# A change to a kernel

A Trainium2 kernel in Tile for eight cores. Each change is traced through the code before it is run; then its result is given, and at the end why.

## The inputs

From the reference program:

~~~python
kernel_name = 'mk_cond_seq_d1_seqx_r2_45b632'
~~~

The reference program's inputs, by name, type and shape, before any split over the cores:

~~~text
x: bfloat16 [2, 2048, 512]
cond_1024: bfloat16 [2, 512]
L0_cond_Wqkv: bfloat16 [512, 1536]
L0_cond_Wproj: bfloat16 [512, 512]
L0_cond_bproj: bfloat16 [512]
L0_cond_W1: bfloat16 [512, 2048]
L0_cond_b1: bfloat16 [2048]
L0_cond_W2: bfloat16 [2048, 512]
L0_cond_b2: bfloat16 [512]
L0_cond_g1: bfloat16 [512]
L0_cond_be1: bfloat16 [512]
L0_cond_g2: bfloat16 [512]
L0_cond_be2: bfloat16 [512]
L0_cond_Wada: bfloat16 [512, 3072]
L0_cond_bada: bfloat16 [3072]
~~~

## The kernel

This version passes the check below.

~~~python
from contextlib import ExitStack
import concourse.bass as bass
from concourse import mybir
from concourse.kernels.custom_comms.operand import DstId, remote_transfer
from concourse.libnrt import TRN2_NUM_CORES_PER_NODE, PhysicalAddress, get_dma_mask_from_physical, logical_to_physical_core_id
BF = mybir.dt.bfloat16
F32 = mybir.dt.float32
I32 = mybir.dt.int32
ALU = mybir.AluOpType
ACTF = mybir.ActivationFunctionType
ENG = mybir.EngineType
GROUPS = [list(range(8))]
D = 512
T = 2048
SCALE = 32.0 ** -0.5
NP = 6
ROW_SUM = (1e-26, 1e30)
def input_shard_spec():
    return {"x": (None, None, None)}
def gather_plan(node_parity):
    phys = [logical_to_physical_core_id(lg, node_parity, trn_type="TRN2") for lg in range(TRN2_NUM_CORES_PER_NODE)]
    plan = {}
    for lg, ph in enumerate(phys):
        root = phys[lg - lg % 8]
        plan[ph] = (lg % 8, root, get_dma_mask_from_physical(ph, root))
    arrivals = {}
    for rank, root, mask in plan.values():
        arrivals[root] = arrivals.get(root, 0) + bin(mask).count("1")
    return plan, arrivals
LAT = 0.2
class Model:
    def __init__(self, **start):
        self.t = start
        self.bank_free = [0.0, 0.0]
        self.bank_open = [False, False]
        self.tasks = []
    def op(self, eng, dur, ready=0.0):
        self.t[eng] = max(self.t[eng], ready) + dur
        return self.t[eng] + LAT
    def pe(self, n, cols, ready=0.0):
        return self.op("PE", n * (cols / 2073 + 0.016), ready)
    def bank(self, n=2):
        free = [f for f, o in zip(self.bank_free[:n], self.bank_open) if not o]
        return min(free) if free else None
    def take(self, n=2):
        i = min((f, -i, i) for i, (f, o) in enumerate(zip(self.bank_free[:n], self.bank_open)) if not o)[2]
        self.bank_open[i] = True
        return i
    def give(self, i, at):
        self.bank_open[i] = False
        self.bank_free[i] = at
    def add(self, rank, gen):
        task = [rank, gen, next(gen, None)]
        if task[2]:
            self.tasks.append(task)
            self.tasks.sort(key=lambda e: e[0])
    def advance(self, task):
        task[2] = next(task[1], None)
        if task[2] is None:
            self.tasks.remove(task)
    def has_work(self):
        for task in self.tasks:
            r = task[2][0]()
            if task[0] >= 10 and task[2][1] and r is not None and r <= self.t["PE"] + 0.5:
                return True
        return False
    def run(self, warm_up, hurry, until=lambda: False):
        while self.tasks and not until():
            now = self.t["PE"]
            pick, later, near = None, None, None
            limit = hurry()
            for task in self.tasks:
                ready, cost, eng = task[2]
                r = ready()
                if r is None:
                    continue
                if cost == 0:
                    if r <= now + 0.1 and (eng is None or self.t[eng] <= now + 0.3):
                        pick = task
                        break
                elif r <= now + 0.05:
                    if task[0] < 10 or limit is None or now + cost <= limit:
                        pick = task
                        break
                    near = near or task
                    continue
                if later is None or r < later[0]:
                    later = (r, task)
            if pick is None:
                if later is None and near is None:
                    raise RuntimeError("the schedule is stuck")
                if later is None:
                    pick = near
                else:
                    idle = min(later[0] - now - 0.1, 0.6)
                    if idle > 0.35:
                        warm_up(int(idle / 0.27))
                        self.t["PE"] = now + 0.27 * int(idle / 0.27)
                        continue
                    pick = later[1]
            self.advance(pick)
def kernel(tc, ins, outs):
    nc = tc.nc
    x, cond = ins["x"], ins["cond_1024"]
    Wqkv, Wproj, bproj = ins["L0_cond_Wqkv"], ins["L0_cond_Wproj"], ins["L0_cond_bproj"]
    W1, b1, W2, b2 = ins["L0_cond_W1"], ins["L0_cond_b1"], ins["L0_cond_W2"], ins["L0_cond_b2"]
    g1, be1, g2, be2 = ins["L0_cond_g1"], ins["L0_cond_be1"], ins["L0_cond_g2"], ins["L0_cond_be2"]
    Wada, bada = ins["L0_cond_Wada"], ins["L0_cond_bada"]
    out = outs[0]
    pid = nc.partition_id()
    bsel = nc.snap(nc.s_assert_within(pid >> 2, 0, 1))
    hg = nc.snap(nc.s_assert_within(pid & 3, 0, 3))
    with ExitStack() as es:
        cst = es.enter_context(tc.sbuf_pool(name="cst", bufs=1))
        wk = es.enter_context(tc.sbuf_pool(name="wk", bufs=2))
        ppool = es.enter_context(tc.sbuf_pool(name="pp", bufs=NP))
        ps_av = es.enter_context(tc.psum_pool(name="ps_av", bufs=1))
        ps_g = es.enter_context(tc.psum_pool(name="ps_g", bufs=1))
        M = Model(PE=22.5, ACT=22.0, DVE=23.5, POOL=23.5)
        n_g = [0]
        def g_tile(shape, dtype, name, i=None):
            if i is None:
                n_g[0] += 1
                i = n_g[0] % 2
            if i > 1:
                t = spare[i // 2 - 1][:, i % 2, :]
                return t if len(shape) == 2 else t.rearrange("p (a b) -> p a b", a=shape[1])
            return ps_g.tile(shape, dtype, name=name, tag=f"g{i}")
        spare = []
        rows = cst.tile([24, 128], BF, name="rows")
        r4 = lambda ap: ap.rearrange("(k c) -> k c", c=128)
        xb = cst.tile([128, 16, D], BF, name="xb")
        xv = x.rearrange("b (n p) f -> b p n f", p=128)[bass.ds(bsel, 1)].rearrange("b p n f -> (b p) n f")
        wada = cst.tile([128, 4, 1024], BF, name="wada", tag="early")
        wadb = cst.tile([128, 4, 2048], BF, name="wadb", tag="big")
        wadav = Wada.rearrange("(k p) n -> p k n", p=128)
        wq = cst.tile([128, 4, 3, 128], BF, name="wq")
        wqv = Wqkv.rearrange("(k p) (j h c) -> p k j h c", p=128, j=3, c=128)
        nc.sync.dma_start(out=xb[:, 0:4, :], in_=xv[:, 0:4, :])
        nc.sync.dma_start(out=wada[:, :, 0:512], in_=wadav[:, :, 0:512])
        nc.scalar.dma_start(out=rows[0:8, :], in_=cond.rearrange("b (k c) -> (b k) c", c=128))
        nc.scalar.dma_start(out=rows[8:16, :], in_=r4(bada[0:1024]))
        nc.scalar.dma_start(out=rows[16:20, :], in_=r4(g1))
        nc.scalar.dma_start(out=rows[20:24, :], in_=r4(be1))
        nc.scalar.preload_act_table_set("natural_log_exp_and_others")
        nc.sync.dma_start(out=wada[:, :, 512:1024], in_=wadav[:, :, 512:1024])
        for j in (1, 0, 2):
            nc.sync.dma_start(out=wq[:, :, j, :], in_=wqv[:, :, j, bass.ds(hg, 1), :].rearrange("p k h c -> p k (h c)"))
        nc.sync.dma_start(out=xb[:, 4:8, :], in_=xv[:, 4:8, :])
        for c in range(2, 4):
            nc.sync.dma_start(out=xb[:, 4 * c:4 * c + 4, :], in_=xv[:, 4 * c:4 * c + 4, :])
        nc.sync.dma_start(out=wadb[:], in_=wadav[:, :, 1024:3072])
        b1r = cst.tile([16, 128], BF, name="b1r")
        nc.sync.dma_start(out=b1r[:], in_=r4(b1))
        vecs = cst.tile([128, 8, D], BF, name="vecs")
        nc.sync.dma_start(out=vecs[:, 0:4, :], in_=bada[1024:3072].rearrange("(o n f) -> o n f", o=1, f=D).broadcast_to([128, 4, D]))
        for i, v in enumerate((bproj, b2, g2, be2)):
            nc.sync.dma_start(out=vecs[:, 4 + i, :], in_=v.rearrange("(o f) -> o f", o=1).broadcast_to([128, D]))
        xr = cst.tile([128, 4, D], BF, name="xr")
        for b in range(2):
            src = x[b].rearrange("(q s a) f -> s a q f", q=4, s=8)[bass.ds(pid, 1)].rearrange("s a q f -> (s a) q f")
            nc.sync.dma_start(out=xr[64 * b:64 * b + 64], in_=src)
        wp = cst.tile([128, 4, D], BF, name="wp")
        nc.sync.dma_start(out=wp[:], in_=Wproj.rearrange("(k p) n -> p k n", p=128))
        w1 = cst.tile([128, 4, 2048], BF, name="w1")
        w2 = cst.tile([128, 16, D], BF, name="w2")
        ident = cst.tile([128, 128], BF, name="ident")
        nc.gpsimd.memset(ident[:], 0.0)
        nc.gpsimd.affine_select(out=ident[:], in_=ident[:], pattern=[[-1, 128]], compare_op=ALU.not_equal, fill=1.0, base=0, channel_multiplier=1)
        cap = cst.tile([128, 4, 128], BF, name="cap")
        nc.gpsimd.memset(cap[:], 3e38)
        nc.gpsimd.affine_select(out=cap[:], in_=cap[:], pattern=[[0, 4], [1, 128]], compare_op=ALU.is_ge, fill=0.0, base=0, channel_multiplier=-1)
        vv = cst.tile([128, 16, 4, 33], BF, name="vv")
        nc.gpsimd.memset(vv[:, :, :, 32:33], 1.0)
        epsc = cst.tile([128, 1], F32, name="epsc")
        nc.vector.memset(epsc[:], 1e-5)
        ones = cst.tile([128, 1], BF, name="ones")
        nc.vector.memset(ones[:], 1.0)
        mhalf = cst.tile([128, 4], F32, name="mhalf")
        nc.gpsimd.memset(mhalf[:], -0.5)
        zero = cst.tile([128, 512], BF, name="zero")
        nc.vector.memset(zero[:], 0.0)
        es.enter_context(tc.manual_schedule(engines={ENG.PE, ENG.Activation, ENG.DVE, ENG.Pool, ENG.SP}))
        def warm_up(n):
            free = M.bank()
            if free is None:
                return
            i = M.take()
            M.give(i, free)
            warm = g_tile([128, 512], F32, "warm", i)
            for _ in range(n):
                nc.tensor.matmul(warm[:], lhsT=zero[:, 0:128], rhs=zero[:], start=True, stop=True)
        def ln_stats(src, st):
            for i, t in enumerate(src):
                nc.vector.bn_stats(st[0][:, i, :], t)
            for i, t in enumerate(src):
                nc.vector.bn_aggr(st[1][:, i, :], st[0][:, i, :])
        def ln_rstd(st, act=False):
            if act:
                nc.scalar.activation(st[2][:], st[1][:, :, 1], ACTF.Ln, bias=epsc[:])
                nc.scalar.activation(st[2][:], st[2][:], ACTF.Exp, scale=-0.5)
                return
            nc.gpsimd.tensor_scalar(st[2][:], st[1][:, :, 1], 1e-5, None, op0=ALU.add)
            nc.gpsimd.tensor_tensor(st[2][:], st[2][:], mhalf[:, 0:st[2].shape[1]], ALU.pow)
        def ln_shift(st):
            nc.vector.scalar_tensor_tensor(st[3][:], st[1][:, :, 0], -1.0, st[2][:], ALU.mult, ALU.mult)
        def ln_tiles(n):
            return [wk.tile([128, n, 6], F32, name=f"st{n}"), wk.tile([128, n, 2], F32, name=f"mv{n}"),
                    wk.tile([128, n], F32, name=f"rs{n}"), wk.tile([128, n], F32, name=f"nm{n}")]
        def normalise(c, st, tiles):
            for i in tiles:
                nc.vector.tensor_scalar(xb[:, 4 * c + i, :], xb[:, 4 * c + i, :], st[2][:, i:i + 1], st[3][:, i:i + 1], op0=ALU.mult, op1=ALU.add)
        def part(st, lo, hi):
            return [t[:, lo:hi] for t in st]
        qT = cst.tile([128, T], BF, name="qT")
        kT = cst.tile([128, T], BF, name="kT")
        warm_up(4)
        tp = g_tile([128, 24], BF, "tp")
        nc.tensor.transpose(tp[:], rows[:], ident[0:24, 0:24])
        warm_up(9)
        cols = cst.tile([128, 24], F32, name="cols")
        nc.vector.tensor_copy(cols[:], tp[:])
        sgm = cst.tile([128, 8], F32, name="sgm")
        nc.vector.tensor_scalar(sgm[:], cols[:, 0:8], -80.0, None, op0=ALU.max)
        nc.scalar.activation(sgm[:], sgm[:], ACTF.Exp, scale=-1.0)
        nc.vector.tensor_scalar(sgm[:], sgm[:], 1.0, None, op0=ALU.add)
        nc.vector.reciprocal(sgm[:], sgm[:])
        sil = cst.tile([128, 2, 4], BF, name="sil")
        nc.vector.tensor_tensor(sil[:].rearrange("p b k -> p (b k)"), cols[:, 0:8], sgm[:], ALU.mult)
        st0 = ln_tiles(4)
        for lo in (0, 2):
            ln_stats([xb[:, lo + i, :] for i in range(2)], part(st0, lo, lo + 2))
            ln_rstd(part(st0, lo, lo + 2), act=True)
        for lo in (0, 2):
            ln_shift(part(st0, lo, lo + 2))
            normalise(0, st0, (lo,))
            i = lo + 1
            nc.scalar.activation(xb[:, i, :], xb[:, i, :], ACTF.Identity, scale=st0[2][:, i:i + 1], bias=st0[3][:, i:i + 1])
        mps = g_tile([128, 8, 2], F32, "mps")
        for ct in range(8):
            for k in range(4):
                nc.tensor.matmul(mps[:, ct, :], lhsT=wada[:, k, 128 * ct:128 * ct + 128], rhs=sil[:, :, k], start=(k == 0), stop=(k == 3))
        moda = cst.tile([128, 8], F32, name="moda")
        nc.vector.tensor_tensor(moda[:], mps[:, :, bass.ds(bsel, 1)].rearrange("p c o -> p (c o)"), cols[:, 8:16], ALU.add)
        G1 = cst.tile([128, 4], F32, name="G1")
        S1 = cst.tile([128, 4], F32, name="S1")
        nc.vector.scalar_tensor_tensor(G1[:], moda[:, 4:8], 1.0, cols[:, 16:20], ALU.add, ALU.mult)
        nc.vector.scalar_tensor_tensor(S1[:], moda[:, 4:8], 1.0, cols[:, 20:24], ALU.add, ALU.mult)
        nc.vector.tensor_tensor(S1[:], S1[:], moda[:, 0:4], ALU.add)
        xmT0 = wk.tile([128, 4, 512], BF, name="xmT")
        def modulate(c, dst, ct, t_ps):
            if c < 2 and ct % 2:
                nc.scalar.activation(dst, t_ps, ACTF.Identity, scale=G1[:, ct:ct + 1], bias=S1[:, ct:ct + 1])
            else:
                nc.vector.tensor_scalar(dst, t_ps, G1[:, ct:ct + 1], S1[:, ct:ct + 1], op0=ALU.mult, op1=ALU.add)
        with tc.psum_pool(name="ps_t", bufs=1) as ps_t:
            t4 = [ps_t.tile([128, 512], BF, name=f"t4{ct}") for ct in range(4)]
            for i in range(4):
                for ct in range(4):
                    nc.tensor.transpose(t4[ct][:, 128 * i:128 * i + 128], xb[:, i, 128 * ct:128 * ct + 128], ident[:])
            for ct in range(4):
                modulate(0, xmT0[:, ct, :], ct, t4[ct][:])
        ps_s = es.enter_context(tc.psum_pool(name="ps_s", bufs=1))
        pk = g_tile([128, 512], F32, "pk")
        pq = g_tile([128, 512], F32, "pq")
        for k in range(4):
            nc.tensor.matmul(pk[:], lhsT=wq[:, k, 1, :], rhs=xmT0[:, k, :], start=(k == 0), stop=(k == 3))
            nc.tensor.matmul(pq[:], lhsT=wq[:, k, 0, :], rhs=xmT0[:, k, :], start=(k == 0), stop=(k == 3))
        st1 = ln_tiles(4)
        ln_stats([xb[:, 4 + i, :] for i in range(2)], part(st1, 0, 2))
        nc.scalar.activation(kT[:, 0:512], pk[:], ACTF.Copy)
        nc.vector.tensor_copy(qT[:, 0:512], pq[:])
        ln_rstd(part(st1, 0, 2), act=True)
        ln_stats([xb[:, 6 + i, :] for i in range(2)], part(st1, 2, 4))
        ln_shift(part(st1, 0, 2))
        normalise(1, st1, (0, 1))
        at = {}
        def when(*keys):
            def ready():
                return max((at[k] for k in keys), default=0.0) if all(k in at for k in keys) else None
            return ready
        def with_bank(*keys):
            def ready():
                r, f = when(*keys)(), M.bank()
                return None if r is None or f is None else max(r, f)
            return ready
        def any_bank(*keys):
            def ready():
                r, f = when(*keys)(), M.bank(6)
                return None if r is None or f is None else max(r, f)
            return ready
        def now():
            return 0.0
        at["loaded"] = 0.0
        def v_proj(c, xmT):
            yield with_bank(("xm", c)), 0.26, None
            g = M.take()
            p = g_tile([128, 4, 128], F32, "v_ps", g)
            for i in range(4):
                if i:
                    yield now, 0.26, None
                for k in range(4):
                    nc.tensor.matmul(p[:, i, :], lhsT=xmT[:, k, 128 * i:128 * i + 128], rhs=wq[:, k, 2, :], start=(k == 0), stop=(k == 3))
                e = M.pe(4, 128)
            nc.vector.tensor_copy(vv[:, 4 * c:4 * c + 4, :, 0:32], p[:].rearrange("p t (h d) -> p t h d", h=4))
            at["v", c] = M.op("DVE", 0.6, e)
            M.give(g, at["v", c])
        def prep(c, arrival):
            at["x", c] = arrival
            st = ln_tiles(4)
            for lo in (0, 2):
                for i in (lo, lo + 1):
                    yield when(("x", c), ("n", 1) if c == 2 else ("q", 2)), 0, "DVE"
                    nc.vector.bn_stats(st[0][:, i, :], xb[:, 4 * c + i, :])
                    M.op("DVE", 0.6)
                for i in (lo, lo + 1):
                    nc.vector.bn_aggr(st[1][:, i, :], st[0][:, i, :])
                e = M.op("DVE", 0.2)
            ln_rstd(st)
            at["rstd", c] = M.op("POOL", 1.1, e)
            yield when(("rstd", c)), 0, "DVE"
            ln_shift(st)
            e = M.op("DVE", 0.2)
            for i in range(4):
                eng, name, dur = (nc.vector, "DVE", 0.33)
                eng.tensor_scalar(xb[:, 4 * c + i, :], xb[:, 4 * c + i, :], st[2][:, i:i + 1], st[3][:, i:i + 1], op0=ALU.mult, op1=ALU.add)
                e = M.op(name, dur, e)
            at["n", c] = e
        silr = cst.tile([128, 4, 2, 64], BF, name="silr")
        def prep1():
            yield now, 0, None
            ln_rstd(part(st1, 2, 4), act=True)
            e = M.op("ACT", 0.5)
            at["rstd", 1] = e
            yield when(("rstd", 1)), 0, None
            ln_shift(part(st1, 2, 4))
            normalise(1, st1, (2, 3))
            at["n", 1] = M.op("DVE", 0.8, e)
            nc.vector.tensor_copy(silr[:], sil[:].rearrange("p b (k o) -> p k b o", o=1).to_broadcast([128, 4, 2, 64]))
            M.op("DVE", 0.35)
        def evacuate(dst, src, e):
            if M.t["ACT"] < M.t["DVE"]:
                nc.scalar.activation(dst, src, ACTF.Copy)
                return M.op("ACT", 0.5, e)
            nc.vector.tensor_copy(dst, src)
            return M.op("DVE", 0.6, e)
        def qkv(c):
            xmT = None
            for cc in (0, 2):
                yield with_bank(("n", c)), 0.26, None
                if xmT is None:
                    xmT = wk.tile([128, 4, 512], BF, name="xmT")
                g = M.take()
                t_ps = g_tile([128, 2, 512], BF, "t_ps2", g)
                for ct in (cc, cc + 1):
                    if ct > cc:
                        yield now, 0.26, None
                    for i in range(4):
                        nc.tensor.transpose(t_ps[:, ct - cc, 128 * i:128 * i + 128], xb[:, 4 * c + i, 128 * ct:128 * ct + 128], ident[:])
                    e = M.pe(4, 128)
                for ct in (cc, cc + 1):
                    modulate(c, xmT[:, ct, :], ct, t_ps[:, ct - cc, :])
                    e = M.op("ACT" if c < 2 and ct % 2 else "DVE", 0.66 if c < 2 and ct % 2 else 0.46, e)
                M.give(g, e)
            at["xm", c] = e
            for j, dst in ((1, kT), (0, qT)):
                yield with_bank(("xm", c)), 0.26, None
                g = M.take()
                p = g_tile([128, 512], F32, "qk_ps", g)
                for k in range(4):
                    if k:
                        yield now, 0.26, None
                    nc.tensor.matmul(p[:], lhsT=wq[:, k, j, :], rhs=xmT[:, k, :], start=(k == 0), stop=(k == 3))
                    e = M.pe(1, 512)
                e = evacuate(dst[:, 512 * c:512 * c + 512], p[:], e)
                M.give(g, e)
            at["q", c] = e
            yield from v_proj(c, xmT)
        plans = [gather_plan(0), gather_plan(1)]
        n_arms = TRN2_NUM_CORES_PER_NODE if plans[0] == plans[1] else 4 * TRN2_NUM_CORES_PER_NODE
        mod = {}
        def token_mods():
            at["wadb"] = 33.0
            m = []
            for i in range(4):
                yield with_bank("wadb", ("q", 2)), 0.26, None
                g = M.take()
                p = g_tile([128, 512], F32, "m_ps", g)
                for k in range(4):
                    if k:
                        yield now, 0.26, None
                    nc.tensor.matmul(p[:], lhsT=silr[:, k].rearrange("p b o -> p (b o)"), rhs=wadb[:, k, 512 * i:512 * i + 512], start=(k == 0), stop=(k == 3))
                    e = M.pe(1, 512)
                t = cst.tile([128, 512], F32 if i != 1 else BF, name=f"mt{i}")
                nc.vector.tensor_tensor(t[:], p[:], vecs[:, i, :], ALU.add)
                e = M.op("DVE", 0.6, e)
                M.give(g, e)
                m.append(t)
            yield with_bank(), 0.1, None
            g = M.take()
            tb = g_tile([128, 16], BF, "tb", g)
            nc.tensor.transpose(tb[:], b1r[:], ident[0:16, 0:16])
            nc.vector.tensor_copy(b1c[:], tb[:])
            M.give(g, M.op("DVE", 0.1, M.pe(1, 16)))
            gta, shm, scm, gtm = m
            G2 = cst.tile([128, 512], BF, name="G2")
            S2 = cst.tile([128, 512], BF, name="S2")
            gb = cst.tile([128, 512], F32, name="gb")
            gb2 = cst.tile([128, 512], F32, name="gb2")
            xg = cst.tile([128, 4, 512], F32, name="xg", tag="early")
            nc.gpsimd.tensor_tensor(gb[:], gta[:], vecs[:, 4, :], ALU.mult)
            nc.gpsimd.tensor_tensor(xg[:, 0, :], xr[:, 0, :], gb[:], ALU.add)
            at["xg"] = M.op("POOL", 2.3, e)
            yield now, 0, "DVE"
            nc.vector.scalar_tensor_tensor(G2[:], scm[:], 1.0, vecs[:, 6, :], ALU.add, ALU.mult)
            M.op("DVE", 0.6)
            yield now, 0, "DVE"
            nc.vector.scalar_tensor_tensor(S2[:], scm[:], 1.0, vecs[:, 7, :], ALU.add, ALU.mult)
            M.op("DVE", 0.6)
            yield now, 0, "DVE"
            nc.vector.tensor_tensor(S2[:], S2[:], shm[:], ALU.add)
            at["mods"] = max(M.op("DVE", 0.35), at["xg"])
            nc.gpsimd.tensor_tensor(gb2[:], gtm[:], vecs[:, 5, :], ALU.mult)
            for q in range(1, 4):
                nc.gpsimd.tensor_tensor(xg[:, q, :], xr[:, q, :], gb[:], ALU.add)
            M.op("POOL", 4.4)
            mod.update(gta=gta, gtm=gtm, G2=G2, S2=S2, xg=xg, gb2=gb2)
        b1c = cst.tile([128, 16], F32, name="b1c")
        oins, ch = {}, {}
        def proj(qb):
            yield with_bank("mods", ("o", qb), ("xn", qb - 1)), 0.5, None
            oin = oins[qb]
            g = M.take()
            t_ps = g_tile([128, 8, 64], BF, "t_ps", g)
            for r in range(8):
                nc.tensor.transpose(t_ps[:, r, :], oin[:, r, :], ident[0:64, 0:64])
            e = M.pe(8, 128)
            oT = wk.tile([128, 4, 2, 64], BF, name="oT", bufs=3)
            nc.vector.tensor_copy(oT[:], t_ps[:].rearrange("p (b h) a -> p h b a", b=2))
            e = M.op("DVE", 0.4, e)
            M.give(g, e)
            at["oT", qb] = e
            yield any_bank(("oT", qb)), 0.26, None
            g = M.take(6)
            p = g_tile([128, 512], F32, "pr_ps", g)
            for h in range(4):
                if h:
                    yield now, 0.26, None
                nc.tensor.matmul(p[:], lhsT=oT[:, h].rearrange("p b a -> p (b a)"), rhs=wp[:, h, :], start=(h == 0), stop=(h == 3))
                e = M.pe(1, 512)
            x2 = wk.tile([128, 512], F32, name="x2")
            nc.vector.tensor_tensor(x2[:], p[:], mod["gta"][:], ALU.mult)
            e = M.op("DVE", 0.6, e)
            M.give(g, e)
            nc.vector.tensor_tensor(x2[:], x2[:], mod["xg"][:, qb, :], ALU.add)
            st = ln_tiles(1)
            ln_stats([x2[:]], st)
            e = M.op("DVE", 1.5)
            ln_rstd(st)
            x2b = wk.tile([128, 512], F32, name="x2b", bufs=4)
            nc.gpsimd.tensor_tensor(x2b[:], x2[:], mod["gb2"][:], ALU.add)
            at["rs2", qb] = M.op("POOL", 1.0, e)
            M.op("POOL", 1.1)
            yield when(("rs2", qb)), 0, None
            ln_shift(st)
            xn = wk.tile([128, 512], BF, name="xn2", bufs=3)
            nc.vector.tensor_scalar(xn[:], x2[:], st[2][:], st[3][:], op0=ALU.mult, op1=ALU.add)
            nc.vector.tensor_tensor(xn[:], xn[:], mod["G2"][:], ALU.mult)
            nc.vector.tensor_tensor(xn[:], xn[:], mod["S2"][:], ALU.add)
            at["xn", qb] = M.op("DVE", 1.4, at["rs2", qb])
            ch[qb] = dict(xn=xn, x2b=x2b)
            yield with_bank(("xn", qb)), 0.3, None
            g = M.take()
            t_ps = g_tile([128, 4, 128], BF, "t_ps", g)
            for ct in range(4):
                nc.tensor.transpose(t_ps[:, ct, :], xn[:, 128 * ct:128 * ct + 128], ident[:])
            e = M.pe(4, 128)
            xT = wk.tile([128, 4, 128], BF, name="xT", bufs=4)
            nc.vector.tensor_copy(xT[:], t_ps[:])
            at["xT", qb] = M.op("DVE", 0.35, e)
            M.give(g, at["xT", qb])
            ch[qb]["xT"] = xT
        hs = []
        def w1_part(qb, half, g4):
            xT = ch[qb]["xT"]
            g = M.take(6)
            hp = g_tile([128, 4, 128], F32, "h_ps", g)
            for i in range(4):
                if i:
                    yield now, 0.26, None
                ht = 4 * g4 + i
                for k in range(4):
                    nc.tensor.matmul(hp[:, i, :], lhsT=w1[:, k, 128 * ht:128 * ht + 128], rhs=xT[:, k, :], start=(k == 0), stop=(k == 3))
                e = M.pe(4, 128)
            if half is None:
                for i in range(4):
                    ht = 4 * g4 + i
                    nc.scalar.activation(hT[:, 3, ht, :], hp[:, i, :], ACTF.Gelu, bias=b1c[:, ht:ht + 1])
                e = M.op("ACT", 1.0, e)
                at["h", qb, g4] = e
            else:
                bias = b1c[:, 4 * g4:4 * g4 + 4].rearrange("p (g o) -> p g o", o=1).to_broadcast([128, 4, 128])
                nc.vector.tensor_tensor(hs[0][:, half, 4 * g4:4 * g4 + 4, :], hp[:], bias, ALU.add)
                e = M.op("DVE", 0.6, e)
            M.give(g, e)
            return e
        def ffn1(qb, half):
            for g4 in range(4):
                yield any_bank(("xT", qb), "w1"), 0.26, None
                if not hs:
                    hs.append(cst.tile([128, 3, 16, 128], F32, name="hs", tag="big"))
                e = yield from w1_part(qb, half, g4)
            at["hs", qb] = e
        def send(qb, ps):
            n = len(ps)
            w = D // n
            Y = (xb[:, 0:8, :], xb[:, 8:16, :], vecs[:], xb[:, 0:8, :])[qb]
            ov = [out[b].rearrange("(q s a) f -> q a s f", q=4, s=8)[qb] for b in range(2)]
            with tc.collective(replica_groups=GROUPS, shared_outs=[Y], sems=1 + n) as cc:
                entered = cc.remote_sem_update_broadcast(cc.sems[n]).ins
                for i, p in enumerate(ps):
                    c = slice(w * i, w * i + w)
                    y1 = wk.tile([128, 512], F32, name="y1")
                    nc.vector.tensor_tensor(y1[:, c], p[:, 0:w], mod["gtm"][:, c], ALU.mult)
                    y = wk.tile([128, w], BF, name=f"yo{n}", bufs=2 * n)
                    nc.vector.tensor_tensor(y[:], y1[:, c], ch[qb]["x2b"][:, c], ALU.add)
                    for arm in tc.SwitchCoreId([ENG.Pool], n=n_arms):
                        plan, arrivals = plans[arm.node_id_4 & 1]
                        rank, root, mask = plan[arm.pa.phys]
                        to = PhysicalAddress.from_phys(root)
                        cc.remote_dma_fused([remote_transfer(dst_ids=[DstId(rid=to.rid, pnc=to.pnc)], dma_engine_mask=mask,
                                                             remote_sem=cc.sems[i].sem, src=y[:], dst=Y[:, rank, c])])
                        if rank == 0:
                            cc.wait_inc(cc.sems[i], arrivals[root], acquire=[Y[:, :, c]])
                    if i == 0:
                        cc.wait_inc(cc.sems[n], entered.remote_sem_inc(), acquire=[Y])
                    for b in range(2):
                        nc.sync.dma_start(out=ov[b][:, :, c], in_=Y[64 * b:64 * b + 64, :, c])
        hT = cst.tile([128, 4, 16, 128], BF, name="hT")
        def w2_part(p, half, ks, c=slice(0, D)):
            for k in ks:
                nc.tensor.matmul(p, lhsT=hT[:, half, k, :], rhs=w2[:, k, c], start=(k == 0), stop=(k == 15))
                e = M.pe(1, c.stop - c.start)
            return e
        def ffn2(qb, half):
            yield any_bank(("hT", qb), "w2"), 0.26, None
            g = M.take(6)
            p = g_tile([128, 512], F32, "y_ps", g)
            for k in range(16):
                if k:
                    yield now, 0.26, None
                e = w2_part(p[:], half, range(k, k + 1))
            at["y", qb] = e
            send(qb, [p])
            M.give(g, M.op("DVE", 1.2, e))
        halves = [(qb, j, a) for qb in range(4) for j in range(4 * qb + 4) for a in range(2)]
        s_half = [ps_s.tile([128, 2, 512], F32, name=f"s{a}", tag=f"s{a}") for a in range(2)]
        Ps, avs = {}, {}
        def first(n):
            qb, j, a = halves[n]
            return max(0, 128 * (j - 4 * qb))
        def qk_ready(n):
            qb, j, a = halves[n]
            if ("q", qb) not in at or (n >= NP and ("pv", n - NP) not in at):
                return None
            return max(at["q", qb], at["exp", n - 2] if n > 1 else 0.0)
        next_qk = [0]
        def paired(qb, j):
            if (qb, j) not in modes:
                modes[qb, j] = M.has_work() and (qb < 3 or j < 5)
            return modes[qb, j]
        modes = {}
        def qk_gen():
            for n, (qb, j, a) in enumerate(halves):
                q0 = first(n)
                w = 512 - q0
                if n == 14:
                    nc.scalar.dma_start(out=w1[:], in_=W1.rearrange("(k p) n -> p k n", p=128))
                    at["w1"] = M.t["ACT"] + 9.0
                if n == 32:
                    nc.scalar.dma_start(out=w2[:], in_=W2.rearrange("(k p) n -> p k n", p=128))
                    at["w2"] = M.t["ACT"] + 9.0
                both = paired(qb, j)
                if a and both:
                    continue
                last = n + 1 if both else n
                next_qk[0] = last
                yield (lambda: qk_ready(last)), w / 2073 + 0.11, None
                for m in range(n, last + 1):
                    for h in (2 * (m % 2), 2 * (m % 2) + 1):
                        nc.tensor.matmul(s_half[m % 2][:, h % 2, q0:512], lhsT=kT[32 * h:32 * h + 32, 128 * j:128 * j + 128],
                                         rhs=qT[32 * h:32 * h + 32, 512 * qb + q0:512 * qb + 512], start=True, stop=True,
                                         tile_position=(32 * h, 0))
                e = M.op("PE", w / 2073 + 0.11)
                for m in range(n, last + 1):
                    P = ppool.tile([128, 2, 512], BF, name="P")
                    Ps[m] = P
                    nc.scalar.activation(P[:, :, q0:512], s_half[m % 2][:, :, q0:512], ACTF.Exp, scale=SCALE)
                    at["exp", m] = M.op("ACT", 0.06 + w / 600, e)
            next_qk[0] = None
            spare.extend(ps_s.tile([128, 2, 512], F32, name=f"x{a}", tag=f"s{a}") for a in range(2))
            M.bank_free += [at["exp", n - 1]] * 2 + [at["exp", n]] * 2
            M.bank_open += [False] * 4
        def hurry():
            n = next_qk[0]
            r = None if n is None else qk_ready(n)
            return None if r is None else max(r, M.t["ACT"] - 0.6) + 0.15
        def mask_gen():
            for n, (qb, j, a) in enumerate(halves):
                if j < 4 * qb:
                    continue
                yield when(("exp", n)), 0, None
                P, q0 = Ps[n], first(n)
                nc.vector.tensor_tensor(P[:, :, q0:q0 + 128], P[:, :, q0:q0 + 128], cap[:, 0:2], ALU.min)
                at["mask", n] = M.op("DVE", 0.2, at["exp", n])
        def pv_gen():
            at["av", -1] = 0.0
            for n, (qb, j, a) in enumerate(halves):
                d = j - 4 * qb
                m = (4 - max(d, 0)) * 2
                yield when(("mask" if d >= 0 else "exp", n), ("v", j // 4), ("av", qb - 1)), 0.025 * m + 0.1, None
                if j == 0 and a == 0:
                    avs[qb] = [ps_av.tile([128, 2, 4, 33], F32, name=f"av{i}", tag=f"av{i}") for i in range(2)]
                P = Ps.pop(n)
                for i in range(max(d, 0), 4):
                    for h in (2 * a, 2 * a + 1):
                        nc.tensor.matmul(avs[qb][i // 2][:, i % 2, h, :], lhsT=P[:, h - 2 * a, 128 * i:128 * i + 128], rhs=vv[:, j, h, :],
                                         start=(j == 0 and i % 2 == 0 and h == 0), stop=(d == i), skip_group_check=True)
                e = M.op("PE", 0.025 * m + 0.1)
                at["pv", n] = e
                if d == 3 and a == 1:
                    finish_block(qb)
                    at["av", qb] = M.op("DVE", 2.2, e)
                    at["o", qb] = at["av", qb] + 3.0
        inv = cst.tile([128, 4, 4, 4, 1], F32, name="inv")
        def share_guard():
            flat = inv[:].rearrange("p b t h o -> p (b t h o)")
            ok = cst.tile([128, 64], F32, name="ok")
            nc.vector.tensor_scalar(ok[:], flat, 1.0 / ROW_SUM[0], None, op0=ALU.is_le)
            nc.vector.scalar_tensor_tensor(ok[:], flat, 1.0 / ROW_SUM[1], ok[:], ALU.is_ge, ALU.mult)
            cnt = cst.tile([128, 16], BF, name="cnt")
            nc.vector.memset(cnt[:], 0.0)
            with nc.allow_low_precision("counts up to 64"):
                nc.vector.reduce_sum(cnt[:, 0:1], ok[:], axis=mybir.AxisListType.X)
            every = cst.tile([128, 8, 16], BF, name="every")
            with tc.collective(replica_groups=GROUPS, shared_outs=[every[:]], sems=1) as cc:
                inc = cc.remote_dma_broadcast_einops(every[:], cnt[:], remote_sem=cc.sems[0], repeat="R p f -> S p R f")
                cc.wait_inc(cc.sems[0], inc, acquire=[every[:]])
            return every
        def guard_count(every):
            p = g_tile([1, 128], F32, "cnt_ps")
            nc.tensor.matmul(p[:], lhsT=ones[:], rhs=every[:].rearrange("p r f -> p (r f)"), start=True, stop=True)
            tot = cst.tile([1, 1], I32, name="tot")
            with nc.allow_low_precision("a whole number below 2^24"):
                nc.vector.reduce_sum(tot[:], p[:], axis=mybir.AxisListType.X)
            return tot
        def finish_block(qb):
            av = avs.pop(qb)
            o = wk.tile([64, 4, 2, 4, 32], BF, name="o")
            for i in range(2):
                rc = inv[:, qb, 2 * i:2 * i + 2]
                nc.vector.reciprocal(rc, av[i][:, :, :, 32:33])
                for g in range(2):
                    r = slice(64 * g, 64 * g + 64)
                    nc.vector.tensor_tensor(o[:, 2 * i:2 * i + 2, g], av[i][r, :, :, 0:32], rc[r].to_broadcast([64, 2, 4, 32]), ALU.mult)
            exchange(qb, o)
        def exchange(qb, o):
            oin = wk.tile([64, 8, 128], BF, name="oin")
            with tc.collective(replica_groups=GROUPS, shared_outs=[oin[:]], sems=1) as cc:
                inc = cc.remote_dma_broadcast_einops(oin[:], o[:].rearrange("p t i h d -> p (t i) (h d)"), remote_sem=cc.sems[0],
                                                     rearrange="R p S c -> S p R c")
                cc.wait_inc(cc.sems[0], inc, acquire=[oin[:]])
            oins[qb] = oin
        def gelu(half):
            nc.scalar.activation(hT[:, half].rearrange("p b c -> p (b c)"), hs[0][:, half].rearrange("p b c -> p (b c)"), ACTF.Gelu)
            return M.op("ACT", 1.76)
        def gelus():
            yield when(("hs", 0), ("hs", 1), ("xT", 2)), 0, None
            M.op("ACT", 1.3, max(at["hs", 0], at["hs", 1]))
            for i in range(2):
                at["hT", i] = gelu(i)
            if next_qk[0] is not None:
                nc.scalar.preload_act_table_set("natural_log_exp_and_others")
                M.op("ACT", 1.3)
                yield when(("hs", 2), ("exp", len(halves) - 1)), 0, None
                M.op("ACT", 1.3)
            yield when(("hs", 2)), 0, None
            at["hT", 2] = gelu(2)
        def tail():
            for g4 in range(4):
                yield any_bank(("xT", 3), "w1"), 0.26, None
                yield from w1_part(3, None, g4)
            p3 = [ps_av.tile([128, 256], F32, name=f"y3{i}", tag=f"av{i}") for i in range(2)]
            lo, hi = slice(0, 256), slice(256, 512)
            for i, (c, g4) in enumerate(((lo, 0), (hi, 0), (lo, 1), (hi, 1), (lo, 2), (hi, 2), (lo, 3), (hi, 3))):
                yield when(("h", 3, g4)), 0.53, None
                w2_part(p3[i % 2][:], 3, range(4 * g4, 4 * g4 + 4), c)
            send(3, p3)
            total.append(guard_count(every[0]))
        total, every = [], []
        def guard():
            yield now, 0, None
            every.append(share_guard())
            M.op("DVE", 0.6)
        def after(*keys):
            yield when(*keys), 0, None
        def chain(*gens):
            for g in gens:
                yield from g
        at["xm", 0] = at["q", 0] = at["xn", -1] = 0.0
        M.add(0, mask_gen())
        M.add(1, qk_gen())
        M.add(2, pv_gen())
        M.add(3, gelus())
        M.add(5, chain(proj(3), guard()))
        M.add(45, chain(after(("xT", 3)), tail()))
        M.add(10, chain(v_proj(0, xmT0), qkv(1), qkv(2), qkv(3)))
        M.add(4, prep1())
        M.add(11, chain(prep(2, 23.5), prep(3, 25.0)))
        M.add(12, token_mods())
        for qb in range(3):
            M.add(21 + qb, proj(qb))
            M.add(31 + qb, ffn1(qb, qb))
        for qb in range(3):
            M.add(41 + qb, ffn2(qb, qb))
        M.run(warm_up, hurry)
        def attention_with_max(qb):
            o = wk.tile([64, 4, 2, 4, 32], BF, name="o")
            for i in range(4):
                qt = 4 * qb + i
                n = 128 * (qt + 1)
                for h in range(4):
                    hp = slice(32 * h, 32 * h + 32)
                    s = hs[0][:, 1].rearrange("p b c -> p (b c)")
                    for c in range(0, n, 512):
                        w = min(n - c, 512)
                        p = spare[c // 512 % 2]
                        nc.tensor.matmul(p[:, 0, 0:w], lhsT=qT[hp, n - 128:n], rhs=kT[hp, c:c + w],
                                         start=True, stop=True, tile_position=(32 * h, 0))
                        nc.vector.tensor_copy(s[:, c:c + w], p[:, 0, 0:w])
                    nc.vector.tensor_tensor(s[:, n - 128:n], s[:, n - 128:n], bound[:], ALU.min)
                    m = wk.tile([128, 1], F32, name="row_max")
                    nc.vector.reduce_max(m[:], s[:, 0:n], axis=mybir.AxisListType.X)
                    nc.vector.tensor_scalar(m[:], m[:], -SCALE, None, op0=ALU.mult)
                    Pf = hT[:, 1].rearrange("p b c -> p (b c)")
                    nc.scalar.activation(Pf[:, 0:n], s[:, 0:n], ACTF.Exp, scale=SCALE, bias=m[:])
                    av = ps_av.tile([128, 33], F32, name="av_max", tag=f"av{h % 2}")
                    for c in range(0, qt + 1, 4):
                        ts = range(c, min(c + 4, qt + 1))
                        t_ps = g_tile([128, 4, 128], BF, "t_ps")
                        for t in ts:
                            nc.tensor.transpose(t_ps[:, t - c, :], Pf[:, 128 * t:128 * t + 128], ident[:])
                        PT = wk.tile([128, 4, 128], BF, name="PT")
                        nc.vector.tensor_copy(PT[:, 0:len(ts)], t_ps[:, 0:len(ts)])
                        for t in ts:
                            nc.tensor.matmul(av[:], lhsT=PT[:, t - c, :], rhs=vv[:, t, h, :], start=(t == 0), stop=(t == qt))
                    rc = wk.tile([128, 1], F32, name="rc_max")
                    nc.vector.reciprocal(rc[:], av[:, 32:33])
                    for g in range(2):
                        r = slice(64 * g, 64 * g + 64)
                        nc.vector.tensor_scalar(o[:, i, g, h, :], av[r, 0:32], rc[r], None, op0=ALU.mult)
            exchange(qb, o)
        in_range = nc.values_load(total[0][0:1, 0:1], min_val=0, max_val=8 * 128 * 64)
        with tc.If(in_range < 8 * 128 * 64):
            bound = cst.tile([128, 128], F32, name="bound")
            nc.gpsimd.memset(bound[:], 3e38)
            nc.gpsimd.affine_select(out=bound[:], in_=bound[:], pattern=[[-1, 128]], compare_op=ALU.is_ge, fill=-3e38, base=0, channel_multiplier=1)
            for qb in range(4):
                nc.scalar.preload_act_table_set("natural_log_exp_and_others")
                attention_with_max(qb)
                M.bank_open = [False] * 6
                at.update({("o", qb): 0.0, ("hT", 0): 0.0})
                for _ in chain(proj(qb), ffn1(qb, 0)):
                    pass
                gelu(0)
                for _ in ffn2(qb, 0):
                    pass
~~~

## The check

Each version is built for the chip and then run in the instruction-level simulator with its race detector on. The run must end, and the outputs must be finite and agree with the reference within bounds. A version can fail by a data race, a semaphore race, a deadlock, NaN or inf, wrong values, a read of memory that it has not written, or a refusal by the build. The simulator fills memory that was never written with NaN and refuses most reads of bytes that still belong to an earlier tile. Tile gives a tile its slot at its first write; tiles of one tag take their slots in the order in which the code first writes them, while other ready work may be reordered; a deadlock over slots is found when the kernel is built.

## Change 1, to the kernel above

~~~diff
--- before.py
+++ after.py
@@ -511,31 +511,42 @@
                     hs.append(cst.tile([128, 3, 16, 128], F32, name="hs", tag="big"))
                 e = yield from w1_part(qb, half, g4)
             at["hs", qb] = e
-        def send(qb, ps):
-            n = len(ps)
-            w = D // n
-            Y = (xb[:, 0:8, :], xb[:, 8:16, :], vecs[:], xb[:, 0:8, :])[qb]
-            ov = [out[b].rearrange("(q s a) f -> q a s f", q=4, s=8)[qb] for b in range(2)]
-            with tc.collective(replica_groups=GROUPS, shared_outs=[Y], sems=1 + n) as cc:
-                entered = cc.remote_sem_update_broadcast(cc.sems[n]).ins
-                for i, p in enumerate(ps):
-                    c = slice(w * i, w * i + w)
-                    y1 = wk.tile([128, 512], F32, name="y1")
-                    nc.vector.tensor_tensor(y1[:, c], p[:, 0:w], mod["gtm"][:, c], ALU.mult)
-                    y = wk.tile([128, w], BF, name=f"yo{n}", bufs=2 * n)
-                    nc.vector.tensor_tensor(y[:], y1[:, c], ch[qb]["x2b"][:, c], ALU.add)
-                    for arm in tc.SwitchCoreId([ENG.Pool], n=n_arms):
-                        plan, arrivals = plans[arm.node_id_4 & 1]
-                        rank, root, mask = plan[arm.pa.phys]
-                        to = PhysicalAddress.from_phys(root)
-                        cc.remote_dma_fused([remote_transfer(dst_ids=[DstId(rid=to.rid, pnc=to.pnc)], dma_engine_mask=mask,
-                                                             remote_sem=cc.sems[i].sem, src=y[:], dst=Y[:, rank, c])])
-                        if rank == 0:
-                            cc.wait_inc(cc.sems[i], arrivals[root], acquire=[Y[:, :, c]])
-                    if i == 0:
-                        cc.wait_inc(cc.sems[n], entered.remote_sem_inc(), acquire=[Y])
-                    for b in range(2):
-                        nc.sync.dma_start(out=ov[b][:, :, c], in_=Y[64 * b:64 * b + 64, :, c])
+        class Gather:
+            def __init__(self, ys):
+                self.stack = ExitStack()
+                self.ys = ys
+                self.cc = self.stack.enter_context(tc.collective(replica_groups=GROUPS, shared_outs=ys, sems=1 + len(ys)))
+                self.entered = self.cc.remote_sem_update_broadcast(self.cc.sems[len(ys)]).ins
+                self.sent = 0
+            def send(self, qb, p, c):
+                cc, i, Y = self.cc, self.sent, self.ys[self.sent]
+                self.sent += 1
+                w = c.stop - c.start
+                y1 = wk.tile([128, 512], F32, name="y1")
+                nc.vector.tensor_tensor(y1[:, c], p, mod["gtm"][:, c], ALU.mult)
+                y = wk.tile([128, w], BF, name=f"yo{w}", bufs=3)
+                nc.vector.tensor_tensor(y[:], y1[:, c], ch[qb]["x2b"][:, c], ALU.add)
+                for arm in tc.SwitchCoreId([ENG.Pool], n=n_arms):
+                    plan, arrivals = plans[arm.node_id_4 & 1]
+                    rank, root, mask = plan[arm.pa.phys]
+                    to = PhysicalAddress.from_phys(root)
+                    cc.remote_dma_fused([remote_transfer(dst_ids=[DstId(rid=to.rid, pnc=to.pnc)], dma_engine_mask=mask,
+                                                         remote_sem=cc.sems[i].sem, src=y[:], dst=Y[:, rank, :])])
+                    if rank == 0:
+                        cc.wait_inc(cc.sems[i], arrivals[root], acquire=[Y])
+                if i == 0:
+                    cc.wait_inc(cc.sems[len(self.ys)], self.entered.remote_sem_inc(), acquire=self.ys)
+                for b in range(2):
+                    ov = out[b].rearrange("(q s a) f -> q a s f", q=4, s=8)[qb][:, :, c]
+                    nc.sync.dma_start(out=ov, in_=Y[64 * b:64 * b + 64])
+                if self.sent == len(self.ys):
+                    self.stack.close()
+        gathers = []
+        def open_gather():
+            yield when("guard"), 0, None
+            last = [wk.tile([128, 8, 256], BF, name="ylast", tag="xmT") for _ in range(2)]
+            gathers.append(Gather([xb[:, 0:8, :], xb[:, 8:16, :], vecs[:], last[0][:], last[1][:]]))
+            at["gather"] = 0.0
         hT = cst.tile([128, 4, 16, 128], BF, name="hT")
         def w2_part(p, half, ks, c=slice(0, D)):
             for k in ks:
@@ -550,8 +561,9 @@
                 if k:
                     yield now, 0.26, None
                 e = w2_part(p[:], half, range(k, k + 1))
+            yield when("gather"), 0, None
             at["y", qb] = e
-            send(qb, [p])
+            gathers[-1].send(qb, p[:], slice(0, D))
             M.give(g, M.op("DVE", 1.2, e))
         halves = [(qb, j, a) for qb in range(4) for j in range(4 * qb + 4) for a in range(2)]
         s_half = [ps_s.tile([128, 2, 512], F32, name=f"s{a}", tag=f"s{a}") for a in range(2)]
@@ -692,16 +704,19 @@
                 yield from w1_part(3, None, g4)
             p3 = [ps_av.tile([128, 256], F32, name=f"y3{i}", tag=f"av{i}") for i in range(2)]
             lo, hi = slice(0, 256), slice(256, 512)
+            yield when(("y", 0), ("y", 1), ("y", 2)), 0, None
             for i, (c, g4) in enumerate(((lo, 0), (hi, 0), (lo, 1), (hi, 1), (lo, 2), (hi, 2), (lo, 3), (hi, 3))):
                 yield when(("h", 3, g4)), 0.53, None
                 w2_part(p3[i % 2][:], 3, range(4 * g4, 4 * g4 + 4), c)
-            send(3, p3)
+            gathers[-1].send(3, p3[0][:], lo)
+            gathers[-1].send(3, p3[1][:], hi)
             total.append(guard_count(every[0]))
         total, every = [], []
         def guard():
             yield now, 0, None
             every.append(share_guard())
             M.op("DVE", 0.6)
+            at["guard"] = 0.0
         def after(*keys):
             yield when(*keys), 0, None
         def chain(*gens):
@@ -712,7 +727,7 @@
         M.add(1, qk_gen())
         M.add(2, pv_gen())
         M.add(3, gelus())
-        M.add(5, chain(proj(3), guard()))
+        M.add(5, chain(proj(3), guard(), open_gather()))
         M.add(45, chain(after(("xT", 3)), tail()))
         M.add(10, chain(v_proj(0, xmT0), qkv(1), qkv(2), qkv(3)))
         M.add(4, prep1())
@@ -761,7 +776,7 @@
                         nc.vector.tensor_scalar(o[:, i, g, h, :], av[r, 0:32], rc[r], None, op0=ALU.mult)
             exchange(qb, o)
         in_range = nc.values_load(total[0][0:1, 0:1], min_val=0, max_val=8 * 128 * 64)
-        with tc.If(in_range < 8 * 128 * 64):
+        with tc.If(in_range < 8 * 128 * 64 + 1):
             bound = cst.tile([128, 128], F32, name="bound")
             nc.gpsimd.memset(bound[:], 3e38)
             nc.gpsimd.affine_select(out=bound[:], in_=bound[:], pattern=[[-1, 128]], compare_op=ALU.is_ge, fill=-3e38, base=0, channel_multiplier=1)
@@ -773,5 +788,6 @@
                 for _ in chain(proj(qb), ffn1(qb, 0)):
                     pass
                 gelu(0)
+                gathers.append(Gather([xb[:, 8 * (qb % 2):8 * (qb % 2) + 8, :]]))
                 for _ in ffn2(qb, 0):
                     pass
~~~

### Trace

1. The hunks in order.
 - `send` becomes a class `Gather`: one `tc.collective` with `sems=1 + len(ys)`, held open by an `ExitStack`, one y buffer and one semaphore per send. The tag `yo{n}` becomes `yo{w}` with `bufs=3`.
 - `open_gather` makes two `ylast` tiles [128,8,256] BF under tag `xmT` and opens a five-buffer gather: two `xb` halves, `vecs`, and the two tiles.
 - `ffn2` waits for `"gather"` while holding its PSUM bank, then sends through `gathers[-1]`.
 - `tail` waits for y0..y2 and then sends two halves, `lo` and `hi`.
 - `guard` sets `at["guard"]`, and `open_gather` joins proj(3)'s chain.
 - The `If` bound becomes 65536 + 1, and the fallback opens a one-buffer gather per block.

2. Indices into `ys`. The sends are three from `ffn2`, with `c=slice(0,512)`, and two from `tail`, with width 256. `tail` waits for `("y", 0..2)`. In `ffn2`, `at["y", qb] = e` and the `send` run in one generator step, so when `tail` resumes `sent` is 3. Y0..Y2 are [128,8,512] and take y[128,512] at `Y[:, rank, :]`. Y3 and Y4 are [128,8,256] and take y[128,256]. At the fifth send `self.sent == 5` and the stack closes. Shapes agree.

3. Semaphores. `sems[0..4]` each carry one send, and `sems[5]` carries the entry broadcast. Root waits `arrivals[root]` on sems[i]; every core waits on sems[5] once, at i == 0. No semaphore is shared by two sends. All cores trace the same generator order, so the sends match across cores. Exchange(3) and `share_guard` have left their collectives before this one opens. No fault.

4. SBUF space, in bytes per partition.
 - `cst`: xb 16384, early 8192, big 24576, wq 3072, vecs 8192, xr 4096, wp 4096, w1 16384, w2 16384, vv 4224, qT and kT 8192, mt 7168, G2 and S2 2048, gb and gb2 4096, hT 16384, and small tiles of about 5600. About 149088.
 - `wk` before: xmT 8192, o 4096, oin 4096, oT 3072, x2 4096, x2b 8192, xn2 3072, xT 4096, y1 4096, yo 4096, PT 2048, small tiles about 768. About 49920.
 - `pp`: 6 × 2048 = 12288. The sum is about 211296.
 - The yo tags go from 2×1024 + 4×512 = 4096 to 3×1024 + 3×512 = 4608. `ylast` is 8×256×2 = 4096, the size of an xmT slot, so that tag does not grow.
 - New total about 211808, against 208 KiB = 212992 (the Trainium skill's SBUF page gives about 208 KiB usable). It fits, with about 1.2 KB spare.

5. Slots of `ylast`. Tag xmT has two slots: chunks 0 and 2 take one, chunks 1 and 3 the other. The last reader of chunk 3 is `v_proj(3)`. `open_gather` runs after proj(3), which needs block 3 attention and hence `("v", 3)`. The slots are free, and no tile of that tag comes later. No slot deadlock.

6. Bank holding. `ffn2` does `g = M.take(6)` and keeps it across `yield when("gather")`. The gather waits for proj(3), whose transposes need `with_bank`, that is g0 or g1 only. Could ffn2(0) and ffn2(1) hold both? Then proj(3) never becomes ready and `run` raises "the schedule is stuck".
 - Exps on ACT sum to about 63 µs. Attention takes about 38 µs of PE in that span, leaving some 32 µs or less for fillers.
 - qkv (14), token_mods (4), proj 0..2 (5) and ffn1 0..2 (15) come first and total about 38, so ffn2 mostly starts near or after the end of `qk_gen`, when four spare banks join.
 - `take(6)` picks the smallest free time, with ties to the higher index, and the spares' free times date from the last exps, so recently used g banks are less likely choices.
 - Three ffn2 holders out of six banks can still land on both g banks. This is possible but not shown; the estimate is too coarse to close it.

7. The forced fallback. The count is at most 65536, so `in_range < 65537` always holds and the recomputation runs.
 - `bound` keeps the lower triangle; elsewhere -3e38 gives exp 0.
 - `spare` tiles are written by matmul before they are copied. `hs[0][:, 1]` holds 2048 fp32 and the row lengths reach 2048. `Pf` is hT[:,1], filled to n before its transposes.
 - `mod["gta"]`, `xg`, `gb2` and `b1c` stay live. The gather has one y, `xb[:, 8*(qb%2):+8]`, and closes on its only send. `M.bank_open = [False]*6` resets the banks, and the yields are ignored.
 - `gelu(0)` reads hs half 0, which `ffn1(qb, 0)` wrote. Nothing wrong appears.

8. Who writes each Y before it is read? The remote copy goes to one destination, `to = PhysicalAddress.from_phys(root)`, into `Y[:, rank, :]`, with root = `phys[lg - lg % 8]`. Only rank 0 receives data, and only rank 0 runs `cc.wait_inc(cc.sems[i], arrivals[root], acquire=[Y])`.
 The store, however, is outside the arm: `nc.sync.dma_start(out=ov, in_=Y[64 * b:64 * b + 64])` runs on all eight cores. On ranks 1..7 what does it read?
 - Y0 and Y1 are `xb`, loaded by DMA and normalised locally: written, under that name.
 - Y2 is `vecs`, filled by `bada[1024:3072]` and the four vectors: written, under that name.
 - Y3 and Y4 are `last[0]` and `last[1]`. They are new tiles under tag `xmT`. No memset, DMA or engine instruction writes them locally, and no remote DMA targets a non-root core.

9. Could something else count as the write on ranks 1..7? The tiles are named in `shared_outs=ys` at the opening and in `acquire=self.ys` on the entry wait, which move no data. `oin` in `exchange` is not a counterexample: `remote_dma_broadcast_einops` fills it on every core. Neither is the earlier `send`, since its Y was always `xb` or `vecs`, both locally written.
 The bytes in those slots were last written as xmT tiles of chunks 2 and 3. So on seven cores the stores of the fourth and fifth sends read bytes of an earlier tile, which the simulator refuses. How the builder marks an acquired `shared_outs` tile is not printed, and that is the one thing that could excuse the read.

10. Remaining operands. `p3[0][:]` [128,256] against `mod["gtm"][:, c]` [128,256] on VectorE has one PSUM input, which is legal. y1 [:, 256:512] is written before it is read. `vecs` is last read by `gb2` and the S2 work before mods, ahead of the gather. `xb` is last read by the chunk 3 transposes. DRAM columns `lo` and `hi` are disjoint.

11. Weighing. The read of `ylast` on non-root cores follows from the printed lines on every schedule that gets that far. The stuck scheduler of step 6 would come earlier, at build, but is only possible. The forced fallback looks sound. The forecast is a refused read of another tile's bytes in the stores of the last two sends, on ranks other than 0.

Verdict before the run: it reads memory that it has not written, or goes out of bounds (chance of passing: 27 in 100).

### Result

The version read memory that it had not written, or went out of bounds.

~~~text
concourse.bass_interp.WorkerFailure: Worker process crashed during simulation: 2 (exit code 1), 3 (exit code 1), 5 (exit code 1), 6 (exit code 1), 7 (exit code 1)
Worker 2 raised RuntimeError: Attempt to read data for sbuf tensor ylast_2056 (id: 193) accessed memory that's potentially conflicting with
- xmT_654 (line 352, id: 71)
(The other workers' errors 
~~~

## Trying a fix

Steps 8 and 9 found this fault. `ylast_2056` is one of the two `ylast` tiles, and `xmT_654` (line 352) is an earlier tile of tag `xmT`. Workers 2, 3, 5, 6 and 7 are non-roots. A repair can write both tiles locally before the gather opens.

~~~diff
--- before.py
+++ after.py
@@ -546,4 +546,6 @@
             yield when("guard"), 0, None
             last = [wk.tile([128, 8, 256], BF, name="ylast", tag="xmT") for _ in range(2)]
+            for t in last:
+                nc.gpsimd.memset(t[:], 0.0)
             gathers.append(Gather([xb[:, 0:8, :], xb[:, 8:16, :], vecs[:], last[0][:], last[1][:]]))
             at["gather"] = 0.0
~~~

Each core now writes every byte of both tiles, so the two last stores read zeros off the root and gathered rows on it. The memsets precede the collective, so its ready signals should hold the peers' copies back, as they do for `xb`. Space and semaphore counts stay the same. The risk is what the crash hid: a race among the five sends, or a fault in the forced fallback, which has not yet been reached. Chance of passing: 77 in 100.

The patched version passed the check.

The run confirms that the local writes end the refused read and that the forced fallback passes; the patched version was not run on a chip. The patch gives both tiles a local write before they are read and gives up no part of the change. The rows that the root stores come from the gather either way, and the passing kernel already stored rows that were not gathered off the root, so the memsets satisfy the check without mending a result. "the two last stores" miscounts: two sends make four stores. Off the root those stores still send zeros to `out`; the other place to mend is the store outside the arm.

## Why change 1 failed

Deciding rule, from the stated check: most reads of bytes that still belong to an earlier tile are refused, the reads of these stores among them. As called here, `cc.wait_inc` only declares a count. A store after the join waits for the count, padded on the other arms, but no data comes with it. Before the change these stores read `xb` and `vecs`, which each core had written locally.

On a chip the non-root store would likely copy stale but harmless bytes into that core's own `out`, as the passing kernel does with `xb` and `vecs`; not run.

The trace in hindsight. Step 8 decided it, with step 9 naming the earlier tile; the message confirms the pair.

Step 3 is false in "every core waits on sems[5]" and "Root waits": `wait_inc` as called here executes nothing; later accesses to the `acquire` buffers wait, and so does the end of the kernel.

Step 6 is false in "proj 0..2 (5)": each `proj` costs 0.62 + 1.05 + 0.31, so three come to about 6, and with the step's other entries the filler sum is about 39, not 38. Its "some 32 µs or less" does not follow from its own figures either: 63 less 38 leaves about 25. Its doubt is settled for this schedule: the build finished and simulation began, and the patched version passed.

Step 9 left the handling of an acquired `shared_outs` tile to an unprinted line; the result shows that it does not excuse the read. Its "seven cores" follows from the single root among eight, while the message lists five workers.

To carry over. When a gather's landing buffer moves from a tile that every core has filled to a fresh tile, check the cores that receive nothing: a store outside the receiver's arm still reads that tile there.
